# A change to a kernel

A Trainium2 kernel in raw Bass. Each change is traced through the code before it is run; then its result is given, and at the end why.

## The inputs

The reference program's inputs, by name, type and shape:

~~~text
x: float32 [6250, 64]
src: int32 [200000]
dst: int32 [200000]
edge_attr_8: float32 [200000, 8]
edge_attr_9: float32 [200000, 9]
L0_gnn_W_in: float32 [64, 64]
L0_gnn_b_in: float32 [64]
L0_gnn_W_l: float32 [3, 64, 128]
L0_gnn_b_l: float32 [3, 64]
L0_gnn_gamma_l: float32 [3, 64]
L0_gnn_beta_l: float32 [3, 64]
L1_gnn_W1: float32 [81, 128]
L1_gnn_b1: float32 [128]
L1_gnn_W2: float32 [128, 128]
L1_gnn_b2: float32 [128]
L1_gnn_W3: float32 [128, 64]
L1_gnn_b3: float32 [64]
L1_gnn_U1: float32 [128, 128]
L1_gnn_ub1: float32 [128]
L1_gnn_ln1_g: float32 [128]
L1_gnn_ln1_b: float32 [128]
L1_gnn_U2: float32 [128, 64]
L1_gnn_ub2: float32 [64]
L1_gnn_ln2_g: float32 [64]
L1_gnn_ln2_b: float32 [64]
L1_gnn_G: float32 [128, 64]
L1_gnn_gb: float32 [64]
~~~

## The kernel

This version passes the check below. Parts that the changes do not touch are left out, as marked.

~~~python
from contextlib import ExitStack
import concourse.bass as bass
from concourse import mybir
F32 = mybir.dt.float32
BF16 = mybir.dt.bfloat16
FP16 = mybir.dt.float16
I32 = mybir.dt.int32
U32 = mybir.dt.uint32
ALU = mybir.AluOpType
ACT = mybir.ActivationFunctionType
AX = mybir.AxisListType
P = 128
N_NODES, D, HID = 6250, 64, 128
N_EDGES, N_ATTR, LAYERS = 200000, 17, 3
J = -(-N_NODES // P)
# ... lines 16 to 20 left out
SLOTS = 4
# ... lines 22 to 36 left out
ET = EPAD // P
WD = 6
WB = -(-P // WD)
LAST_WD = (P - (WB - 2) * WD) // 2
BLOCKS = 5
WQ = BLOCKS * WB
WG = -(-J // BLOCKS)
NW = WQ * WG
WT = 2
WE = WT * P
GE = 8
EROWS = EPAD // GE - P // GE + 1
WCOLS = WD * J
# ... lines 50 to 63 stand in the diff
READ_AT = 16
RING = 4
BODIES = J // RING
LGROUPS = BODIES + 1
PARTS = 3
FIRST_COLS = PARTS * (D + 1)
HALVES = (0, (J + 1) // 2), ((J + 1) // 2, J)
MAX_RANGE = 40.0
NORM_MAX = 8.0
LN_EPS = 1e-5
SUM_EPS = 1e-30
LEAST_SUM = 1e-18
END_GROUPS = [(0, 7), (7, 7), (14, 7), (21, 7), (28, 7), (35, 7), (42, 4), (46, 3)]
# ... lines 77 to 94 left out
def build(nc, x_in, dst_in, prev_in, first_in, src_in, rows_in, attr_in, w_in, v_in, out):
    with ExitStack() as ctx:
        def sb(name, shape, dt=F32):
            return ctx.enter_context(nc.sbuf_tensor(name, shape, dt))
# ... lines 99 to 107 left out
        count_d = nc.dram_tensor("count_d", (J, P, J * P), FP16).ap()
        weights = sb("weights", [P, W_TOTAL])
        rowvec = sb("rowvec", [P, V_TOTAL])
        ident = sb("ident", [P, P])
        neg_ident = sb("neg_ident", [D, D])
        ones = sb("ones", [P, P])
        shift = sb("shift", [P, P])
        wrap = sb("wrap", [P, P])
        upto = sb("upto", [P, P])
        src_all = sb("src_all", [P, ET + SLOTS * TB], I32)
        xres = sb("xres", [P, J, D])
        hbuf = sb("hbuf", [P, J, D])
        ybuf = sb("ybuf", [P, J, D])
        wide = sb("wide", [P, J, P])
        ends = sb("ends", [P, J, P])
        mean, var, rstd, end_tile, end_f, start_f, has, degree = (sb(n, [P, J]) for n in (
            "mean", "var", "rstd", "end_tile", "end_f", "start_f", "has", "degree"))
        end_idx = sb("end_idx", [P, J], I32)
        stage = sb("stage", [P, 2, GT, P])
        stageT = sb("stageT", [P, 2, GT * P])
        idx = sb("idx", [P, SLOTS, TB], I32)
        m_idx = sb("m_idx", [P, LOOP, TB], I32)
        win_no, win_base = sb("win_no", [P, WG], I32), sb("win_base", [P, WG])
        lane_i, lane_f, step_22, lane_block = sb("lane_i", [P, 1], I32), sb("lane_f", [P, 1]), sb("step_22", [P, BLOCKS - 1], I32), sb("lane_block", [P, 8])
        win_last, win_tile, win_edge, win_after = (sb(n, [P, WG]) for n in ("win_last", "win_tile", "win_edge", "win_after"))
        win_int = sb("win_int", [P, WG], I32)
# ... lines 134 to 140 stand in the diff
        extreme = sb("extreme", [P, 2 * D])
        w3T = extreme[0:D, :]
        diag = sb("diag", [P, 2 * D])
        bound = sb("bound", [P, LAYERS * D])
        peak = sb("peak", [P, 4])
        shift_c = sb("shift_c", [P, D])
        use_counts = sb("use_counts", [P, 1], I32)
        arena = sb("arena", [P, 20368])
        def carve(at, n, parts=P):
            return arena[0:parts, at:at + n]
        rows = carve(0, BODY).rearrange("p (k t f) -> p k t f", k=SLOTS, t=TB)
        outrow = carve(2048, BODY).rearrange("p (k t f) -> p k t f", k=SLOTS, t=TB)
        segmask = carve(4096, BODY).rearrange("p (k e) -> p k e", k=SLOTS)
        scan = carve(6144, BODY + 1)
        top = carve(8208, BODY + 1, D)
        bufA = carve(10272, BODY).rearrange("p (k e) -> p k e", k=SLOTS)
        bufB = carve(12320, BODY).rearrange("p (k e) -> p k e", k=SLOTS)
        attrT = carve(14368, BODY, N_ATTR).rearrange("p (k e) -> p k e", k=SLOTS)
        slots_at = 0
        def ring(n, parts=P):
            nonlocal slots_at
            slots_at += n * BE
            return carve(slots_at - n * BE, n * BE, parts).rearrange("p (k e) -> p k e", k=n)
# ... lines 164 to 166 left out
        m_out = carve(slots_at, OUT_RING * TB * ROW).rearrange("p (k t f) -> p k t f", k=OUT_RING, t=TB)
        of_h, of_rows = (carve(n * J * ROW, J * ROW).rearrange("p (j f) -> p j f", j=J) for n in range(2))
        hT = wide[0:D + 2, :, :].rearrange("p j f -> p (j f)")
        drop_l, keep_l, dst_l, prev_l = (carve(n * ET, ET) for n in range(4))
        dst_l, prev_l = dst_l.bitcast(I32), prev_l.bitcast(I32)
        first_squares = carve(4 * ET, J * D).rearrange("p (j d) -> p j d", j=J)
        WIN_AT = 4 * ET + J * D
        win_rows = carve(WIN_AT, WG * P, WQ).bitcast(I32).rearrange("p (c e) -> p c e", c=WG)
        win_upto = carve(WIN_AT + WG * P, WG * P, WQ).rearrange("p (c e) -> p c e", c=WG)
        iota_i = carve(WIN_AT + 2 * WG * P, WCOLS).bitcast(I32)
        key_hi = [carve(4 * ET + n * WE, WE, WQ).bitcast(I32).rearrange("p (i e) -> p i e", i=WT) for n in range(2)]
        firsts = carve(16416, ET).bitcast(I32)
        win_edges = wide[0:WQ, :, :].rearrange("p j f -> p (j f)")[:, 0:2 * WG * WE].bitcast(I32)
        win_dst, win_src = (win_edges.rearrange("p (g i two e) -> p g i two e", g=WG, i=WT, two=2)[:, :, :, n, :]
                            for n in range(2))
        key_a, key_b = (ends[0:WQ, :, :].rearrange("p j f -> p (j f)")[:, n * WG * WE:(n + 1) * WG * WE]
                        .rearrange("p (g i e) -> p g i e", g=WG, i=WT) for n in range(2))
# ... lines 184 to 198 stand in the diff
        first_sums = wide[:, :, 0:D + 1]
        over_wide = wide[:, :, :].rearrange("p j f -> p (j f)")
        parts = [flat.bitcast(BF16).rearrange("p (a c) -> p a c", a=J)
                 for flat in (carve(at, J * PARTS * D // 2), over_wide[:, 0:J * PARTS * D // 2])]
        last_shift = diag[:, 0:D]
        ps = ctx.enter_context(nc.psum_tensor("ps", [P, 8, 512], F32))
        xT = [ps[:, k, :] for k in range(SLOTS)]
        back = [ps[:, SLOTS + k, :] for k in range(SLOTS)]
        m_in, m_term, m_back = ([ps[:, b + k, :] for k in range(n)] for b, n in ((0, 2), (2, TERM_RING), (2 + TERM_RING, 2)))
        def W(name):
            a, r, c = W_COLS[name]
            return weights[0:r, a:a + c]
        def V(name, a=0, n=None):
            s, c = V_COLS[name]
            return rowvec[:, s + a:s + a + (c if n is None else n)]
# ... lines 214 to 232 left out
        hot_ready, win_counted, block_part, block_free, bank_free = (sem(n) for n in (
            "hot_ready", "win_counted", "block_part", "block_free", "bank_free"))
        src_hot_ready, act_hot_ready, square_ready = (sem(n) for n in ("src_hot_ready", "act_hot_ready", "square_ready"))
        block_stored = [sem(f"block_stored{r}") for r in range(2)]
        block_loaded = [sem(f"block_loaded{r}") for r in range(RING)]
        exp_in, exp_done, rest_ready, part_done, parts_ready, block_used, sums_read = (sem(n) for n in (
            "exp_in", "exp_done", "rest_ready", "part_done", "parts_ready", "block_used", "sums_read"))
# ... lines 240 to 244 left out
        either = iter([hot_ready, win_counted, block_part, block_free, bank_free, src_hot_ready, act_hot_ready, square_ready,
# ... lines 246 to 302 left out
        def tiles(k):
            return (0, 1) if isinstance(k, int) and k == 0 else (RING * k - RING + 1, RING)
        def of_tiles(t, k):
            a, n = tiles(k)
            return t[:, bass.ds(a, n)] if len(t.shape) == 2 else t[:, bass.ds(a, n), :]
        def late_block(l, k, b):
            first = (l - 1) * J + (0 if isinstance(k, int) and k == 0 else b - RING + 1)
# ... lines 310 to 321 left out
        def _(sp):
# ... lines 323 to 341 left out
            def store_rows(e, c, i):
                for k in range(SLOTS):
                    sp.wait_ge(e.out_ready, SLOTS * c + k + 1 + SLOTS)
                    sp.dma_start(edge_rows[bass.ds(i * BODY + k * BE, BE), :].rearrange("(t p) f -> p t f", p=P),
# ... lines 346 to 348 left out
            def by_edges():
# ... lines 350 to 355 left out
                with sp.Fori(0, LAYERS) as l:
                    with sp.Fori(0, NB) as i:
                        c = l * NB + i
                        for k in range(SLOTS):
                            sp.wait_ge(e0.fall_done, SLOTS * c + k + 1)
                            sp.dma_start(segmask[0:D, k, :],
                                         drop_d[:, bass.ds((i + 1) * BODY + k * BE, BE)].partition_broadcast(D))\
# ... lines 363 to 368 left out
                with sp.Fori(0, NG) as g:
                    sp.wait_ge(node_used, G_TABLE + g + 3)
                    sp.dma_start(p_rows[:, bass.ds(g * GT, GT), :], wide[:, bass.ds(g * GT, GT), :]).then_inc(p_stored, DMA)
                load_hT(NG)
            def by_counts():
                def store_block(j, r, n):
                    sp.wait_ge(block_part, PAIRS * (j + 1))
                    sp.dma_start(count_d[bass.ds(j, 1), :, :].rearrange("o p c -> (o p) c"),
# ... lines 377 to 383 left out
                def load_block(l, k, b):
                    r, n, i = late_block(l, k, b)
                    sp.wait_ge(block_used, max(J + RING, J + i + 1) if isinstance(i, int) else J + i + 1)
                    sp.dma_start(blocks[r].rearrange("p a d -> p (a d)"),
                                 count_d[bass.ds(i - (l - 1) * J, 1), :, :].rearrange("o p c -> (o p) c"))\
# ... lines 389 to 408 left out
            def load_mask(s, k):
                sp.dma_start(m_mask[:, k, :], keep_d[:, bass.ds(s * BE, BE)].partition_broadcast(P))\
                  .then_inc(e1.mask_loaded[k], DMA)
            def load_attr(s, k):
                sp.dma_start(m_attr[:, k, :], attr_in[:, bass.ds(s * BE, BE)]).then_inc(e1.attr_loaded[k], DMA)
# ... lines 414 to 429 left out
            def store_rows_of(s, k):
                sp.wait_ge(e1.out_ready, 2 * (s + 1))
                sp.dma_start(scan_rows[bass.ds(s * BE, BE), :].rearrange("(t p) f -> p t f", p=P), m_out[:, k, :, :])\
                  .then_inc(e1.stored[k], DMA)
            def move_slot(s, k):
                late = not isinstance(s, int)
# ... lines 436 to 452 left out
            for i, (a, n) in enumerate(END_GROUPS):
# ... lines 454 to 457 left out
        def _(pool):
            for t in (ident, neg_ident, shift, wrap):
                pool.memset(t[:, :], 0.0).then_inc(consts, 1)
            for t in (ones, upto):
# ... lines 462 to 465 left out
            pool.iota(step_22[:, :], [[WB, BLOCKS - 1]], base=WB, channel_multiplier=0).then_inc(ids_ready, 1)
            pool.iota(step_i[:, :], [[P // GE, WT]], base=0, channel_multiplier=0).then_inc(ids_ready, 1)
            pool.iota(iota_i[:, :], [[1, WCOLS]], base=0, channel_multiplier=0).then_inc(ids_ready, 1)
# ... lines 469 to 476 left out
            for c in range(WG):
                pool.indirect_dma_start(win_rows[:, c, :], None, dst_tiles,
                                        bass.IndirectOffsetOnAxis(ap=win_int[0:WQ, c:c + 1].bitcast(U32), axis=0))\
                    .then_inc(win_fetched, DMA)
            pool.wait_ge(gran_known, 1)
            for g in range(WG):
                for n in range(WT):
                    to = 2 * (g * WE + n * P)
                    pool.indirect_dma_start(win_edges[:, to:to + 2 * P], None, rows_in,
                                            bass.IndirectOffsetOnAxis(ap=gran[0:WQ, g, n:n + 1].bitcast(U32), axis=0))\
                        .then_inc(gran_fetched[g // 2], DMA)
            def gather(e, c, i, table, width):
                for k in range(SLOTS):
                    pool.wait_ge(e.xt_done, SLOTS * c + k + 1)
                    pool.tensor_copy(idx[:, k, :], src_all[:, bass.ds(i * (SLOTS * TB) + k * TB, TB)])\
# ... lines 492 to 494 left out
                    for t in range(TB):
                        pool.indirect_dma_start(rows[:, k, t, 0:width], None, table,
                                                bass.IndirectOffsetOnAxis(ap=idx[:, k, t:t + 1].bitcast(U32), axis=0))\
                            .then_inc(e.gathered[k // 2], DMA)
            def fetch_end(j, fetched):
                pool.indirect_dma_start(ends[:, j, :], None, edge_rows,
                                        bass.IndirectOffsetOnAxis(ap=end_idx[:, j:j + 1].bitcast(U32), axis=0))\
# ... lines 502 to 505 left out
            with pool.If_eq(counts, 0):
                pool.wait_ge(tile_known, 1)
                for j in range(J):
                    pool.indirect_dma_start(wide[:, j, :].bitcast(I32), None, dst_tiles,
                                            bass.IndirectOffsetOnAxis(ap=end_idx[:, j:j + 1].bitcast(U32), axis=0))\
# ... lines 511 to 525 left out
            def gather_rows(i, k, tiles_of):
# ... lines 527 to 530 left out
                for t in range(tiles_of):
                    pool.indirect_dma_start(m_rows[:, k, t, :], None, p_tab,
                                            bass.IndirectOffsetOnAxis(ap=m_idx[:, k, t:t + 1].bitcast(U32), axis=0))\
# ... lines 534 to 541 left out
            for i, (a, n) in enumerate(END_GROUPS):
                for j in range(a, a + n):
                    pool.indirect_dma_start(of_rows[:, j, :], None, scan_rows,
                                            bass.IndirectOffsetOnAxis(ap=end_idx[:, j:j + 1].bitcast(U32), axis=0))\
                        .then_inc(rows_fetched[i], DMA)
        @block.tensor
        def _(pe):
# ... lines 549 to 556 left out
            def multiply(n, s, width, products, slots):
                pe.wait_ge(node_copied, n + 3)
                pe.wait_ge(node_used, n + 3 - slots)
                bank = 4 + 2 * s if slots == 2 else 4
                for w, cols in products:
                    per = 512 // cols
                    for t in range(GT):
                        last = pe.matmul(ps[:, bank + t // per, (t % per) * cols:(t % per + 1) * cols],
                                         stageT[0:width, s, t * P:(t + 1) * P], w, start=True, stop=True)
                    bank += 2
# ... lines 567 to 591 left out
            for g in range(WG):
# ... lines 593 to 595 left out
                for n, key in enumerate((key_a, key_b)):
                    for i in range(WT):
                        last = pe.transpose(ps[:, 4 + 2 * (g % 2) + n, i * WQ:(i + 1) * WQ], key[:, g, i, :], ident[0:WQ, 0:WQ])
# ... lines 599 to 602 left out
            pe.matmul(ps[:, 1, 0:P], ones[:, :], diag[:, :], start=True, stop=True).then_inc(ext_spread, 1)
            pe.matmul(ps[:, 2, 0:1], ones[:, :], peak[:, 3:4], start=True, stop=True).then_inc(ext_spread, 1)
            def layer_product(l):
                node_phase(l * NG + G_LAYER, 2 * D, [(weights[:, bass.ds(l * D + W_COLS["w_l"][0], D)], D)])
            def by_edges():
# ... lines 608 to 614 left out
                with pe.Fori(0, LAYERS) as l:
                    with pe.Fori(0, NB) as i:
# ... lines 617 to 630 left out
                        for k in range(SLOTS):
# ... lines 632 to 634 left out
                            for t in range(TB):
                                o = k * BE + t * P + 1
                                pe.transpose(back[k][:, t * P:t * P + D], top[:, o:o + P], ident[0:D, 0:D])
                                last = pe.transpose(back[k][:, t * P + D:(t + 1) * P], scan[0:D, o:o + P], ident[0:D, 0:D])
                            last.then_inc(e0.back_done, 1)
                    layer_product(l)
                node_phase(G_TABLE, D, [(W("W1x"), HID)], turned=D + 2)
                pe.wait_ge(node_used, G_TABLE + NG + 2)
                pe.sem_inc(node_turned, G_AFTER - G_TABLE - NG)
                pe.sem_inc(node_product, G_AFTER - G_TABLE - NG)
            def by_counts():
                def block_sums(block, bank, rhs, a0=0, a1=J):
                    for a in range(a0, a1):
                        last = pe.matmul(ps[:, bank, 0:rhs.shape[2]], blocks[block][:, a, :], rhs[:, a, :],
                                         start=(a == 0), stop=(a == J - 1), skip_group_check=True)
                    if a1 == J:
# ... lines 651 to 667 stand in the diff
                    pe.wait_ge(block_part, PAIRS * (j + 1))
                    pe.wait_ge(sums_read, j + 1)
                def late_wait(l, k, b):
                    r, n, i = late_block(l, k, b)
                    pe.wait_ge(sums_read, max(J + 2, J + i - 1) if isinstance(i, int) else J + i - 1)
                    pe.wait_ge(block_loaded[r], DMA * n)
                def late_sums(l, k, b):
                    late_wait(l, k, b)
                    r, _, _ = late_block(l, k, b)
                    block_sums(r, r, parts[l - 1])
                def turn_tiles(l, k):
                    n = G_TILES + (l - 1) * LGROUPS + k
                    pe.wait_ge(node_staged, n + 1)
# ... lines 681 to 693 left out
                def turn_table(k):
                    pe.wait_ge(table_staged, k + 1)
                    if not isinstance(k, int) or k > 0:
# ... lines 697 to 701 left out
                def multiply_table(k):
                    pe.wait_ge(table_copied, k + 1)
                    if not isinstance(k, int) or k > 0:
# ... lines 705 to 709 left out
                def body(l, k, begun=0):
                    late = l == LAYERS - 1 and not (isinstance(k, int) and k == 1)
# ... lines 712 to 738 left out
                def open_layer(l, cut):
                    firsts = [(0, 0)] + [(1, b) for b in range(RING - 1)]
                    pe.wait_ge(parts_ready, PARTS + 2 * l + BODIES - 1)
                    for n, (k, b) in enumerate(firsts):
# ... lines 743 to 752 left out
                pe.sem_inc(win_counted, WSLOTS)
                for k in range(WB):
                    count_window(0, k)
                pe.wait_ge(parts_ready, 2 + PARTS)
                with pe.Fori(0, J // 2) as i:
                    for r in range(2):
                        j = 2 * i + r
                        for k in range(WB):
# ... lines 761 to 763 left out
                            if k in SUMS_AT:
                                n = SUMS_AT.index(k)
# ... lines 766 to 770 left out
                pe.matmul(ps[:, 3, 0:J], ones[:, :], degree[:, :], start=True, stop=True).then_inc(ends_summed, 1)
# ... lines 772 to 795 left out
            def hidden_in(s, k, lap, tiles_of=TB):
                x = m_in[k % 2]
                pe.wait_ge(e1.attr_loaded[k % ATTR_RING], DMA * ((LOOP // ATTR_RING) * lap + k // ATTR_RING + 1))
                if not isinstance(lap, int) or s >= 2:
# ... lines 800 to 867 left out
            for i, (a, n) in enumerate(END_GROUPS):
# ... lines 869 to 871 left out
        def _(act):
            def copy_turned(n, s, width, **func):
                act.wait_ge(node_turned, n + 1)
                act.wait_ge(node_product, n + 1)
                act.activation(stageT[0:width, s, :], ps[0:width, 2 * s:2 * s + 2, :].rearrange("p b c -> p (b c)")[:, 0:GT * P],
                               **(func or {"func": ACT.Copy})).then_inc(node_copied, 1)
# ... lines 878 to 885 left out
            def copy_out(e, c):
                act.wait_ge(e.out_free, c + 1)
                for k in range(SLOTS):
                    act.wait_ge(e.back_done, c * SLOTS + k + 1 + SLOTS)
                    act.activation(outrow[:, k, :, :].rearrange("p t f -> p (t f)"), back[k], ACT.Copy)\
                        .then_inc(e.out_ready, 1)
            act.sem_inc(node_copied, 2)
            junk = ends[:, :, :].rearrange("p j f -> p (j f)")
            act.wait_ge(firsts_loaded, DMA)
            act.wait_ge(afters_ready, 1)
            for n, g in enumerate(range(DVE_SEARCHES, WG)):
                if n >= 4:
                    act.wait_ge(win_searched, n - 3)
                act.activation(junk[:, (n % 4) * ET:(n % 4 + 1) * ET], firsts, ACT.Sign, bias=win_after[:, g:g + 1],
                               accum_out=win_tile[:, g:g + 1]).then_inc(win_searched, 1)
            sqrt(NORM_IN)
# ... lines 902 to 910 stand in the diff
                act.activation(ends[:, :, D:P], ends[:, :, D:P], ACT.Ln).then_inc(ln_done, 1)
                node_phase(l * NG + G_LAYER, 2 * D)
                sqrt(NORM_L + l)
            def fold():
                act.wait_ge(w3_turned, 1)
                act.activation(w3T, ps[0:D, 7, 0:P], ACT.Copy).then_inc(w3_copied, 1)
            def by_edges():
                def search(j):
                    if j >= 4:
                        act.wait_ge(nodes_searched, j - 3)
                    act.activation(junk[:, (j % 4) * ET:(j % 4 + 1) * ET], firsts, ACT.Sign, bias=after_node[:, j:j + 1],
                                   accum_out=sign_sum[:, j:j + 1]).then_inc(nodes_searched, 1)
# ... lines 923 to 940 left out
                for g in range(NG):
                    if g >= 1:
                        act.wait_ge(hT_stored, g * DMA)
                    copy_turned(G_TABLE + g, g % 2, D + 2, func=ACT.Relu)
                    act.wait_ge(node_copied, G_TABLE + g + 3)
                    act.dma_start(hT_d[:, g * GT * P:(g + 1) * GT * P], stageT[0:D + 2, g % 2, :]).then_inc(hT_stored, DMA)
                act.wait_ge(node_product, G_TABLE + NG + 2)
                act.sem_inc(sd_ready, NORM_END - NORM_P - 1)
                act.sem_inc(node_copied, G_AFTER - G_TABLE - NG)
            def by_counts():
                act.sem_inc(block_free, 2)
                act.sem_inc(bank_free, PAIRS)
                def exponential(l, out):
                    for n, (a, b) in enumerate(HALVES):
                        act.wait_ge(exp_in, 2 * l + n + 1)
                        act.activation(ends[:, a:b, 0:D], ybuf[:, a:b, :], ACT.Exp)
                        act.activation(out[:, a:b, 0:D], ybuf[:, a:b, :], ACT.Exp).then_inc(exp_done, 1)
                    for n, (a, b) in enumerate(HALVES):
# ... lines 959 to 965 stand in the diff
                        two, wd = 2 + 2 * (m % 3), WD if m < PAIRS - 1 else LAST_WD
                        act.wait_ge(win_counted, WB * j + 2 * (m + 1) + WSLOTS)
                        act.activation(blocks[r][:, :, 2 * m * WD:2 * m * WD + 2 * wd].rearrange("p a (w d) -> p a w d", w=2),
                                       ps[:, two:two + 2, 0:wd * J].rearrange("p w (d a) -> p a w d", a=J), ACT.Copy)\
# ... lines 970 to 994 stand in the diff
                    act.wait_ge(floored, 2 + (l - 1) * LGROUPS + k)
                    sums = of_tiles(ends, k)[:, :, D:P]
                    act.sem_inc(alone, 1)
                    act.activation(sums, sums, ACT.Ln).then_inc(ln_done, 1)
                def copy_tiles(l, k):
                    n, cols = G_TILES + (l - 1) * LGROUPS + k, tiles(k)[1] * P
                    act.wait_ge(node_turned, n + 1)
                    act.wait_ge(node_product, n + 2)
                    act.activation(stageT[:, 0, 0:cols], ps[:, 4, 0:cols], ACT.Copy).then_inc(node_copied, 1)
                def copy_table(k):
                    cols = tiles(k)[1] * P
                    act.wait_ge(table_turned, k + 1)
                    if not isinstance(k, int) or k > 0:
                        act.wait_ge(table_product, k)
                    if not isinstance(k, int) or k > 0:
                        act.wait_ge(hT_stored, DMA * k)
                    act.activation(stageT[0:D + 2, 1, 0:cols], ps[0:D + 2, 7, 0:cols], ACT.Relu).then_inc(table_copied, 1)
                    act.wait_ge(table_copied, k + 1)
                    act.sem_inc(alone, 1)
                    act.dma_start(hT_d[:, bass.ds(tiles(k)[0] * P, cols)], stageT[0:D + 2, 1, 0:cols]).then_inc(hT_stored, DMA)
# ... lines 1015 to 1028 left out
                def tiles_part(k):
                    act.wait_ge(rest_ready, 2 * 2 + k + 1)
                    act.sem_inc(alone, 1)
                    act.activation(of_tiles(parts[1], k)[:, :, D:2 * D], of_tiles(ybuf, k), ACT.Copy).then_inc(part_done, 1)
                def body(l, k):
                    copy_tiles(l, k - 1)
                    if l == LAYERS - 1 and not (isinstance(k, int) and k == 1):
# ... lines 1036 to 1084 left out
            def second_silu(s, k):
                act.wait_ge(e1.w2_done, s + 1)
                act.activation(m_term[k % TERM_RING], m_term[k % TERM_RING], ACT.Silu, bias=W("b2")).then_inc(e1.silu2_done, 1)
            def rows_out(s, k, lap):
                for h in range(2):
                    act.wait_ge(e1.back_done, 2 * s + h + 1)
                    if h == 0 and (not isinstance(lap, int) or s >= OUT_RING):
                        act.wait_ge(e1.stored[k % OUT_RING], DMA * ((LOOP // OUT_RING) * lap + k // OUT_RING))
                    act.activation(m_out[:, k % OUT_RING, BACK_HALF * h:BACK_HALF * (h + 1), :].rearrange("p t f -> p (t f)"),
                                   m_back[h][:, 0:BACK_HALF * ROW], ACT.Copy).then_inc(e1.out_ready, 1)
# ... lines 1095 to 1114 left out
            def keep_h(q):
                act.wait_ge(h_multiplied, q + 1)
                n = min(4 * q + 4, J) - 4 * q
                if n > 2:
                    act.activation(of_h[:, 4 * q:4 * q + 4, :].rearrange("p (b t) f -> p b (t f)", b=2),
                                   ps[:, 2 * (q % 2):2 * (q % 2) + 2, 0:2 * ROW], ACT.Copy).then_inc(h_kept, 1)
                else:
                    act.activation(of_h[:, 4 * q:4 * q + n, :].rearrange("p t f -> p (t f)"),
                                   ps[:, 2 * (q % 2), 0:n * ROW], ACT.Copy).then_inc(h_kept, 1)
            def square_u(i, a, n):
                act.wait_ge(u_ready, i + 1)
                act.activation(ends[:, a:a + n, :], of_rows[:, a:a + n, 0:HID], ACT.Square).then_inc(u_squared, 1)
            def square_v(i, a, n):
                act.wait_ge(v_added, i + 1)
                act.activation(hbuf[:, a:a + n, :], ybuf[:, a:a + n, :], ACT.Square).then_inc(v_squared, 1)
            def roots(n, u, v):
                act.wait_ge(var_ready, NORM_END + n)
                for i, r, x in ((u, rstd, var), (v, start_f, mean)):
                    if i is not None:
                        at, size = END_GROUPS[i]
                        last = act.activation(r[:, at:at + size], x[:, at:at + size], ACT.Sqrt)
                last.then_inc(sd_ready, 1)
            def gates(i0, i1):
                act.wait_ge(u_ready, i1)
                a, b = END_GROUPS[i0][0], sum(END_GROUPS[i1 - 1])
                part = of_rows[:, a:b, HID:ROW]
                act.activation(part, part, ACT.Sigmoid).then_inc(gate_done, 1)
            def hidden_update(i, n):
# ... lines 1143 to 1145 left out
                act.activation(stageT[:, i % 2, 0:n * P], ps[:, 4:6, :].rearrange("p b c -> p (b c)")[:, 0:n * P], ACT.Silu,
                               scale=W("ln1_g"), bias=W("ln1_b")).then_inc(u_done, 1)
            for q in range(KEEP_UNITS):
                keep_h(q)
            for i, (a, n) in enumerate(END_GROUPS):
# ... lines 1151 to 1162 left out
        def _(dve):
# ... lines 1164 to 1170 left out
            def per_node(a, n):
                return a.unsqueeze(2).to_broadcast([P, a.shape[1], n])
            def per_feature(a, reps):
                return a.unsqueeze(1).to_broadcast([P, reps, a.shape[1]])
            def center(link, a):
# ... lines 1176 to 1179 left out
                link(dve.tensor_tensor(a, a, m.unsqueeze(2).to_broadcast([r, n, width]), ALU.subtract))
# ... lines 1181 to 1193 left out
            def group(buf, g):
                return buf[:, bass.ds(g * GT, GT), :]
            def product(bank, cols):
                return ps[:, bank:bank + 2, :].rearrange("p b c -> p (b c)")[:, 0:GT * cols]\
                    .rearrange("p (t c) -> p t c", c=cols)
            def node_phase(n0, stage_group, use_group, square=None):
# ... lines 1200 to 1202 left out
                def use(g, s):
                    dve.wait_ge(node_product, n0 + g + 3)
                    use_group(g, s).then_inc(node_used, 1)
                    if square:
# ... lines 1207 to 1210 left out
                        dve.tensor_reduce(var[:, bass.ds(g * GT, GT)], group(squared, g), AX.X, ALU.add).then_inc(squares_summed, 1)
# ... lines 1212 to 1237 left out
            link(dve.scalar_tensor_tensor(wide_by, lane_no, -float(WB), lane_f[:, :], ALU.mult, ALU.add))
            link(dve.tensor_scalar(wide_by, wide_by, float(WB - 1), float(WD - LAST_WD), ALU.is_ge, ALU.mult))
            link(dve.scalar_tensor_tensor(wide_by, lane_no, float(WB * WD - P), wide_by, ALU.mult, ALU.add))
# ... lines 1241 to 1266 left out
            to = win_edge[0:WQ, :]
            link(dve.tensor_tensor(win_upto, win_rows, win_last[0:WQ, :].unsqueeze(2).to_broadcast([WQ, WG, P]), ALU.is_le))
            link(dve.tensor_reduce(to, win_upto, AX.X, ALU.add))
            link(dve.scalar_tensor_tensor(to, win_tile[0:WQ, :], float(P), to, ALU.mult, ALU.add))
            link(dve.tensor_copy(win_int[0:WQ, :], to))
            link(dve.tensor_scalar(win_int[0:WQ, :], win_int[0:WQ, :], GE.bit_length() - 1, None, ALU.logical_shift_right))
            link(dve.tensor_copy(to, win_int[0:WQ, :]))
            link(dve.tensor_tensor(gran_f[0:WQ, :, :], to.unsqueeze(2).to_broadcast([WQ, WG, WT]),
                                   step_f[0:WQ, :].unsqueeze(1).to_broadcast([WQ, WG, WT]), ALU.add))
            dve.tensor_copy(gran[0:WQ, :, :], gran_f[0:WQ, :, :]).then_inc(gran_known, 1)
            dve.wait_ge(sd_ready, NORM_IN)
            in_link(dve.reciprocal(rstd[:, :], rstd[:, :]))
            dve.wait_ge(loaded, LOADS * DMA)
            node_phase(G_IN, lambda g, s: dve.tensor_tensor(stage[:, s, :, 0:D], group(ybuf, g),
                                                            per_node(rstd[:, bass.ds(g * GT, GT)], D), ALU.mult),
                       lambda g, s: dve.tensor_tensor(group(hbuf, g), product(4 + 2 * s, D), per_feature(V("b_in"), GT), ALU.add))
            dve.sem_inc(h_ready, 1)
            link(dve.tensor_copy(iota_s[:, :, :], iota_i[:, 0:P].unsqueeze(2).to_broadcast([P, P, HOT_COLS])))
            dve.wait_ge(edges_loaded, 2 * DMA)
            link(dve.tensor_tensor(keep_l, dst_l, prev_l, ALU.not_equal))
            dve.tensor_scalar(drop_l, keep_l, -BIG, None, ALU.mult).then_inc(masks_ready, 1)
# ... lines 1288 to 1294 stand in the diff
            by_layer = bound[:, :].rearrange("p (l d) -> p l d", l=LAYERS)
            link(dve.scalar_tensor_tensor(babs, beta, -1.0, beta, ALU.mult, ALU.max))
            link(dve.scalar_tensor_tensor(by_layer, by_layer, NORM_MAX, babs, ALU.mult, ALU.add))
            link(dve.tensor_scalar(bound[:, :], bound[:, :], 0.5, None, ALU.mult))
            link(dve.memset(peak[:, :], 0.0))
            link(dve.tensor_reduce(peak[:, 1:2], bound[:, :], AX.X, ALU.max))
            link(dve.tensor_scalar(peak[:, 1:2], peak[:, 1:2], 0.5 * MAX_RANGE, None, ALU.is_gt))
            for g in range(WG):
                dve.wait_ge(gran_fetched[g // 2], min(2, WG - g // 2 * 2) * WT * DMA)
                hi = key_hi[g % 2]
                link(dve.tensor_scalar(hi, win_src[:, g, :, :], 7, None, ALU.logical_shift_right))
                link(dve.scalar_tensor_tensor(key_a[:, g, :, :], win_dst[:, g, :, :], float(J), hi, ALU.mult, ALU.add))
                link(dve.scalar_tensor_tensor(key_b[:, g, :, :], hi, -float(P), win_src[:, g, :, :], ALU.mult, ALU.add))
                dve.tensor_scalar(key_a[:, g, :, :], key_a[:, g, :, :], win_base[0:WQ, g:g + 1], None, ALU.subtract)\
                    .then_inc(keys_ready, 1)
            last_dst = win_dst[:, :, WT - 1, P - 1:P].rearrange("p g o -> p (g o)")
            link(dve.scalar_tensor_tensor(win_edge[0:WQ, :], last_dst, -float(WD), win_last[0:WQ, :], ALU.add, ALU.is_le))
            link(dve.tensor_reduce(peak[0:WQ, 0:1], win_edge[0:WQ, :], AX.X, ALU.max))
# ... lines 1313 to 1331 left out
            def center_update():
                link = Chain(centered, center_link.n)
                for a in (W("UGx")[:, 0:HID], W("UGa")[:, 0:HID], W("U2"), V("ub2")):
                    center(link, a.unsqueeze(1))
# ... lines 1336 to 1354 left out
            link(dve.tensor_scalar(rstd[:, 1:2], ps[:, 2, 0:1], 0.0, None, ALU.is_equal))
# ... lines 1356 to 1371 left out
            def layer_tail(l):
                link = Chain(chain["l"], l * LAYER_LINKS)
                bias = rowvec[:, bass.ds(l * D + V_COLS["b_l"][0], D)]
                def stage_group(g, s):
                    dve.tensor_copy(stage[:, s, :, 0:D], group(hbuf, g))
                    return dve.tensor_tensor(stage[:, s, :, D:2 * D], group(ends, g)[:, :, 0:D],
                                             per_node(has[:, bass.ds(g * GT, GT)], D), ALU.mult)
                node_phase(l * NG + G_LAYER, stage_group,
                           lambda g, s: dve.tensor_tensor(group(ybuf, g), product(4 + 2 * s, D), per_feature(bias, GT), ALU.add),
# ... lines 1381 to 1386 left out
                for name, op in (("gamma", ALU.mult), ("beta", ALU.add)):
                    row = rowvec[:, bass.ds(l * D + V_COLS[name][0], D)]
# ... lines 1389 to 1394 left out
            def by_edges():
# ... lines 1396 to 1451 left out
                def stage_h(g, s):
                    dve.tensor_copy(stage[:, s, :, D:D + 2], group(deg_one, g))
                    return dve.tensor_tensor(stage[:, s, :, 0:D], group(ybuf, g), per_node(rstd[:, bass.ds(g * GT, GT)], D), ALU.mult)
# ... lines 1455 to 1463 left out
            def by_counts():
                def make_parts(l, out):
# ... lines 1466 to 1470 left out
                    for n, (a, b) in enumerate(HALVES):
                        dve.wait_ge(exp_done, 2 * l + n + 1)
                        dve.tensor_tensor(ybuf[:, a:b, :], ends[:, a:b, 0:D], part[0][:, a:b, :], ALU.subtract).then_inc(rest_ready, 1)
                    for n, (a, b) in enumerate(HALVES):
                        dve.wait_ge(part_done, 2 * l + n + 1)
                        dve.tensor_tensor(part[2][:, a:b, :], ybuf[:, a:b, :], part[1][:, a:b, :], ALU.subtract).then_inc(parts_ready, 1)
                def read_first_sums(j, r):
                    dve.wait_ge(block_used, j + 1 + RING)
                    dve.tensor_reduce(first_sums[:, bass.ds(j, 1), :].rearrange("p o d -> p (o d)"),
                                      ps[:, r % 2, 0:FIRST_COLS].rearrange("p (n d) -> p d n", n=PARTS), AX.X, ALU.add)\
                        .then_inc(sums_read, 1)
                def counted_ends():
# ... lines 1483 to 1486 left out
                    link(dve.tensor_tensor_scan(start_f[:, :], ones[:, 0:J], end_tile[:, :], 0.0, ALU.mult, ALU.add))
                    link(dve.tensor_tensor(end_f[:, :], end_f[:, :], start_f[:, :], ALU.add))
                    last_edges(link)
                def aggregate_first():
                    link = Chain(chain["agg"])
                    dve.wait_ge(sums_read, J + 2)
                    dve.tensor_scalar(ends[:, :, D:P], first_sums[:, :, 0:D], LEAST_SUM, None, ALU.max).then_inc(floored, 1)
                    link(dve.tensor_scalar(has[:, :], first_sums[:, :, D], 1.0, None, ALU.min))
                    dve.tensor_copy(degree[:, :], first_sums[:, :, D]).then_inc(degrees_known, 1)
                    dve.wait_ge(ln_done, 1)
                    link(dve.tensor_tensor(ends[:, :, 0:D], ends[:, :, D:P], per_feature(shift_c[:, :], J), ALU.add))
                    link(dve.scalar_tensor_tensor(shift_c[:, :], shift_c[:, :], 0.5, bound[:, 0:D], ALU.mult, ALU.add))
                    link(dve.scalar_tensor_tensor(last_shift, shift_c[:, :], 0.5, bound[:, D:2 * D], ALU.mult, ALU.add))
                    dve.sem_inc(alone, 1)
                def source_hots(j, b):
# ... lines 1502 to 1524 stand in the diff
                dve.wait_ge(keys_copied, 2 * WG)
                make_parts(0, first_parts)
                dve.sem_inc(sums_read, 2)
                source_hots(0, 0)
                one_hots(0)
                one_hots(1)
# ... lines 1531 to 1537 stand in the diff
                dve.wait_ge(ends_summed, 1)
                counted_ends()
                layer_tail(0)
                make_parts(1, parts[0])
                center_update()
                shifts = (None, shift_c[:, :], last_shift)
                def read_sums(l, k, b):
                    r, _, i = late_block(l, k, b)
                    dve.wait_ge(block_used, RING + J + i + 1)
                    dve.tensor_reduce(ends[:, bass.ds(i - (l - 1) * J, 1), D:P].rearrange("p o d -> p (o d)"),
                                      ps[:, r, 0:PARTS * D].rearrange("p (n d) -> p d n", n=PARTS), AX.X, ALU.add)\
                        .then_inc(sums_read, 1)
                def floor_sums(l, k):
                    dve.wait_ge(sums_read, J + 2 + (l - 1) * J + RING * k + 1)
                    sums = of_tiles(ends, k)[:, :, D:P]
                    dve.tensor_scalar(sums, sums, LEAST_SUM, None, ALU.max).then_inc(floored, 1)
# ... lines 1554 to 1605 left out
                def stage_table(link, k):
# ... lines 1607 to 1610 left out
                    if not isinstance(k, int) or k > 0:
# ... lines 1612 to 1622 left out
                def body(link, l, k):
# ... lines 1624 to 1627 left out
                    if l == LAYERS - 1 and not (isinstance(k, int) and k == 1):
# ... lines 1629 to 1701 left out
            def next_idx(s, k):
                dve.wait_ge(e1.in_done, s + 2 + ROW_RING)
                dve.tensor_copy(m_idx[:, k:k + 2, :].rearrange("p k t -> p (k t)"),
                                src_all[:, bass.ds((s + LOOP) * TB, 2 * TB)]).then_inc(e1.idx_ready, 1)
            def scan_slot(s, k, lap):
                dve.wait_ge(e1.mask_loaded[k], DMA * (lap + 1))
                dve.wait_ge(e1.silu2_done, s + 1)
                if not isinstance(lap, int) or s >= SCAN_RING:
                    dve.wait_ge(e1.back_done, 2 * (s - SCAN_RING + 1))
                if isinstance(lap, int) and s == 0:
# ... lines 1712 to 1738 left out
            def variances(u, v):
                if v is not None:
# ... lines 1741 to 1744 left out
                if u is not None:
# ... lines 1746 to 1750 left out
            def inverses(step, u, v):
                dve.wait_ge(sd_ready, NORM_END + step)
                for i, r in ((u, rstd), (v, start_f)):
                    if i is not None:
# ... lines 1755 to 1761 left out
            def finish(i, a, n):
# ... lines 1763 to 1766 left out
                dve.wait_ge(gate_done, 1 + sum(i >= i1 for _, i1 in GATES_AT.values()))
                link(dve.tensor_tensor(v, v, of_rows[:, a:a + n, HID:ROW], ALU.mult))
                dve.tensor_tensor(xres[:, a:a + n, :], xres[:, a:a + n, :], v, ALU.add).then_inc(y_ready, 1)
            for i, (a, n) in enumerate(END_GROUPS):
# ... lines 1771 to 1790 left out
def kernel(**inputs):
# ... lines 1792 to 1818 left out
    for name, (at, r, c) in W_COLS.items():
        w[:r, at:at + c] = parts[name]
# ... lines 1821 to 1834 left out
~~~

## The check

Each version is built for the chip and then run in the instruction-level simulator with its race detector on. The run must end, and the outputs must be finite and agree with the reference within bounds. A version can fail by a data race, a semaphore race, a deadlock, NaN or inf, wrong values, a read of memory that it has not written, or a refusal by the build. The simulator fills memory that was never written with NaN and refuses most reads of bytes that still belong to an earlier tile.

## Change 1, to the kernel above

~~~diff
--- before.py
+++ after.py
@@ -50,14 +50,13 @@
 DVE_SEARCHES = 5
 WSLOTS = 4
 PAIRS = WB // 2
-ACT_AT = 11, 15, 19
-ACT_HOTS = len(ACT_AT)
 BATCH = WB // 2
 HOT_COLS = BATCH * WT
-HOT_RING = BATCH
-HOT_LEAD = HOT_RING - 2
-BATCH_LEAD = 2
-DVE_HOTS = WB * WT - ACT_HOTS
+HOT_SLOTS = (PAIRS + 1) // 2
+SLOT_OF = [u % (HOT_SLOTS - 1) if u < PAIRS - 1 else HOT_SLOTS - 1 for u in range(PAIRS)]
+BATCH_AT = BATCH // 2
+TILES = 2 * WT
+KEY_UNIT = 2.0 ** -10
 NO_DST = 1 << 20
 LAST_OF_BANK = [max(m for m in range(PAIRS) if m % 3 == n) + 1 for n in range(3)]
 SUMS_AT = range(4, 22, 2)
@@ -134,7 +133,6 @@
         gran_f, gran = sb("gran_f", [P, WG, WT]), sb("gran", [P, WG, WT], I32)
         step_i, step_f = sb("step_i", [P, WT], I32), sb("step_f", [P, WT])
         node_no, after_node, sign_sum = (sb(n, [P, J]) for n in ("node_no", "after_node", "sign_sum"))
-        iota_w = sb("iota_w", [P, WCOLS], FP16)
         zero_row = sb("zero_row", [1, ROW])
         deg_one = sb("deg_one", [P, J, 2])
         w_fold = sb("w_fold", [P, ROW])
@@ -184,15 +182,15 @@
         BLK = J * P
         at = RING * BLK // 2
         blocks = [carve(r * BLK // 2, BLK // 2).bitcast(FP16).rearrange("p (a d) -> p a d", a=J) for r in range(RING)]
-        keyT_a = carve(at, WT * NW).rearrange("p (i w) -> p i w", i=WT)
-        keyT_b = carve(at + WT * NW, WT * NW // 2).bitcast(BF16).rearrange("p (w i) -> p w i", i=WT)
-        hot_at = at + WT * NW + WT * NW // 2
-        hot_a = carve(hot_at, HOT_RING * WT * WCOLS // 2).bitcast(BF16).rearrange("p (s i c) -> p s i c", s=HOT_RING, i=WT)
+        keyT_a = carve(at, WT * NW // 2).bitcast(FP16).rearrange("p (w i) -> p w i", i=WT)
+        keyT_b = carve(at + WT * NW // 2, WT * NW // 2).bitcast(BF16).rearrange("p (w i) -> p w i", i=WT)
+        hot_at = at + WT * NW
+        hot_a = carve(hot_at, HOT_SLOTS * TILES * WCOLS // 2).bitcast(BF16).rearrange("p (s c n) -> p s c n", s=HOT_SLOTS, n=TILES)
+        iota_w = carve(20368 - TILES * WCOLS // 2, TILES * WCOLS // 2).bitcast(FP16).rearrange("p (c n) -> p c n", n=TILES)
         hot_b = [t.bitcast(BF16).rearrange("p (c n) -> p c n", n=HOT_COLS)
                  for t in (carve(2 * BLK // 2 + J * FIRST_COLS // 2 + 1, HOT_COLS * P // 2),
                            stageT[:, :, :].rearrange("p s c -> p (s c)")[:, 0:HOT_COLS * P // 2])]
         over_stage = stage[:, :, :, :].rearrange("p s t f -> p (s t f)")
-        squares = [over_stage[:, n * (WCOLS // 2):(n + 1) * (WCOLS // 2)].bitcast(BF16) for n in range(2)]
         iota_s = over_stage[:, 2 * GT * P - HOT_COLS * P // 2:2 * GT * P].bitcast(BF16).rearrange("p (c n) -> p c n", n=HOT_COLS)
         first_parts = carve(2 * BLK // 2, J * FIRST_COLS // 2 + 1).bitcast(BF16)[:, 0:J * FIRST_COLS]\
             .rearrange("p (a c) -> p a c", a=J)
@@ -651,17 +649,15 @@
                         last.then_inc(block_used, 1)
                 def count_window(j, k):
                     w = WB * j + k
-                    bank, slot, b = 2 + 2 * (k // 2 % 3) + k % 2, k % HOT_RING, k // BATCH
+                    bank, slot, b = 2 + 2 * (k // 2 % 3) + k % 2, SLOT_OF[k // 2], k // BATCH
                     if k % BATCH == 0:
                         pe.wait_ge(src_hot_ready, 2 * j + b + 1)
                     if k % 2 == 0:
                         m = k // 2
                         pe.wait_ge(bank_free, PAIRS * j + (PAIRS + m - 2 if m >= 3 else LAST_OF_BANK[m]))
-                    pe.wait_ge(hot_ready, DVE_HOTS * j + WT * (k + 1) - sum(at <= k for at in ACT_AT))
-                    if k in ACT_AT:
-                        pe.wait_ge(act_hot_ready, ACT_HOTS * j + ACT_AT.index(k) + 1)
+                        pe.wait_ge(hot_ready, PAIRS * j + m + 1)
                     for i in range(WT):
-                        last = pe.matmul(ps[:, bank, 0:WCOLS], hot_b[b][:, :, (k % BATCH) * WT + i], hot_a[:, slot, i, :],
+                        last = pe.matmul(ps[:, bank, 0:WCOLS], hot_b[b][:, :, (k % BATCH) * WT + i], hot_a[:, slot, :, (k % 2) * WT + i],
                                          start=(i == 0), stop=(i == WT - 1))
                     last.then_inc(win_counted, 1)
                 def first_sums_ready(j):
@@ -902,9 +898,9 @@
             node_phase(G_IN, D, func=ACT.Relu)
             for g in range(WG):
                 act.wait_ge(keys_turned, g + 1)
-                for n, out in enumerate((keyT_a, keyT_b.rearrange("p w i -> p i w"))):
-                    act.activation(out[:, :, g * WQ:(g + 1) * WQ],
-                                   ps[:, 4 + 2 * (g % 2) + n, 0:WT * WQ].rearrange("p (i w) -> p i w", i=WT), ACT.Copy)\
+                for n, (out, unit) in enumerate(((keyT_a, KEY_UNIT), (keyT_b, 1.0))):
+                    act.activation(out[:, g * WQ:(g + 1) * WQ, :].rearrange("p w i -> p i w"),
+                                   ps[:, 4 + 2 * (g % 2) + n, 0:WT * WQ].rearrange("p (i w) -> p i w", i=WT), ACT.Copy, scale=unit)\
                         .then_inc(keys_copied, 1)
             def layer_product(l):
                 act.wait_ge(floored, l + 1)
@@ -959,7 +955,7 @@
                         act.wait_ge(rest_ready, 2 * l + n + 1)
                         each = out.shape[2] // PARTS
                         act.activation(out[:, a:b, each:each + D], ybuf[:, a:b, :], ACT.Copy).then_inc(part_done, 1)
-                def fill_block(j, r, last=False):
+                def fill_block(j, r):
                     act.wait_ge(block_free, j + 1)
                     act.wait_ge(block_used, j + RING - 1)
                     for m in range(PAIRS):
@@ -970,25 +966,11 @@
                             .then_inc(block_part, 1)
                         act.wait_ge(block_part, PAIRS * j + m + 1)
                         act.sem_inc(bank_free, 1)
-                        ahead = 2 * m + HOT_LEAD
-                        if ahead in ACT_AT:
-                            one_hot(j, ahead)
-                def one_hot(j, k):
-                    at = ACT_AT.index(k)
-                    n = ACT_HOTS * j + at
-                    act.wait_ge(win_counted, WB * j + k + 1 - HOT_RING + WSLOTS)
-                    if at == 0:
-                        act.wait_ge(act_hot_ready, n)
-                    act.activation(squares[at % 2], iota_w[:, :], ACT.Square, scale=-1.0,
-                                   bias=keyT_a[:, WT - 1, bass.ds(WB * j + k, 1)]).then_inc(square_ready, 1)
-                    act.wait_ge(square_ready, n + 1)
-                    act.activation(hot_a[:, k % HOT_RING, WT - 1, :], squares[at % 2], ACT.Relu, scale=-1.0, bias=ones[:, 0:1])\
-                        .then_inc(act_hot_ready, 1)
                 exponential(0, first_parts)
                 with act.Fori(0, J // 2) as i:
                     for r in range(2):
                         fill_block(2 * i + r, r)
-                fill_block(J - 1, 0, last=True)
+                fill_block(J - 1, 0)
                 layer_product(0)
                 exponential(1, parts[0])
                 def log(l, k):
@@ -1288,7 +1270,7 @@
             dve.wait_ge(masks_ready, 1)
             dve.tensor_scalar(keep_l, keep_l, -1.0, 1.0, ALU.mult, ALU.add).then_inc(masks_ready, 1)
             link(dve.tensor_scalar(win_base[:, :], win_base[:, :], float(J), None, ALU.mult))
-            link(dve.tensor_copy(iota_w[:, :], iota_i[:, :]))
+            link(dve.tensor_scalar(iota_w[:, :, :], iota_i[:, :].unsqueeze(2).to_broadcast([P, WCOLS, TILES]), KEY_UNIT, None, ALU.mult))
             link(dve.scalar_tensor_tensor(bound[:, :], V("gamma"), -1.0, V("gamma"), ALU.mult, ALU.max))
             babs = ybuf[:, 0:LAYERS, :]
             beta = V("beta").rearrange("p (l d) -> p l d", l=LAYERS)
@@ -1502,23 +1484,26 @@
                     keys = keyT_b[:, bass.ds(WB * j + BATCH * b, BATCH), :].rearrange("p w i -> p (w i)")
                     dve.tensor_tensor(hot_b[b], iota_s[:, :, :], keys.unsqueeze(1).to_broadcast([P, P, HOT_COLS]),
                                       ALU.is_equal).then_inc(src_hot_ready, 1)
-                def one_hots(j, sums=None):
-                    for k in range(WB):
-                        w, slot = WB * j + k, k % HOT_RING
-                        if k % 2 == 0 and not (isinstance(w, int) and w + 2 <= HOT_RING):
-                            dve.wait_ge(win_counted, w + 2 - HOT_RING + WSLOTS)
-                        if k == BATCH - BATCH_LEAD:
+                def one_hots(j, sums=None, last=False):
+                    for u in range(PAIRS):
+                        same = [v for v in range(PAIRS) if SLOT_OF[v] == SLOT_OF[u]]
+                        back = u - max(v for v in same if v < u) if u > min(same) else u + PAIRS - max(same)
+                        if u > min(same) or not isinstance(j, int) or j > 0:
+                            dve.wait_ge(win_counted, WB * j + 2 * (u - back + 1) + WSLOTS)
+                        if u == BATCH_AT:
                             if not isinstance(j, int) or j > 0:
                                 dve.wait_ge(win_counted, WB * j + WSLOTS)
                             source_hots(j, 1)
-                        if k == WB - BATCH_LEAD:
-                            dve.wait_ge(win_counted, WB * j + BATCH + WSLOTS)
-                            source_hots(j + 1, 0)
-                        if k == READ_AT and sums is not None:
+                        if u == READ_AT // 2 and sums is not None:
                             read_first_sums(j - 2, sums)
-                        for t in range(WT - (k in ACT_AT)):
-                            dve.tensor_scalar(hot_a[:, slot, t, :], iota_w[:, :], keyT_a[:, t, bass.ds(w, 1)], None, ALU.is_equal)\
-                                .then_inc(hot_ready, 1)
+                        pair_hots(j, u)
+                    if not last:
+                        dve.wait_ge(win_counted, WB * j + BATCH + WSLOTS)
+                        source_hots(j + 1, 0)
+                def pair_hots(j, u):
+                    keys = keyT_a[:, bass.ds(WB * j + 2 * u, 2), :].rearrange("p w i -> p (w i)")
+                    dve.tensor_tensor(hot_a[:, SLOT_OF[u], :, :], iota_w[:, :, :],
+                                      keys.unsqueeze(1).to_broadcast([P, WCOLS, TILES]), ALU.is_equal).then_inc(hot_ready, 1)
                 dve.wait_ge(masks_stored, 6 * DMA)
                 for n in range(PARTS):
                     dve.memset(first_parts[:, :, n * (D + 1) + D], float(n == 0)).then_inc(parts_ready, 1)
@@ -1531,7 +1516,7 @@
                 with dve.Fori(1, J // 2) as i:
                     for r in range(2):
                         one_hots(2 * i + r, r)
-                one_hots(J - 1, 0)
+                one_hots(J - 1, 0, last=True)
                 read_first_sums(J - 2, 1)
                 read_first_sums(J - 1, 0)
                 aggregate_first()
~~~

### Trace

1. The diff, in order.
 - Constants: the ACT_* and HOT_* lead names go; HOT_SLOTS, SLOT_OF, BATCH_AT, TILES and KEY_UNIT come.
 - The `iota_w` tensor goes and becomes an arena carve of FP16 `[P, 294, 4]`.
 - `keyT_a` turns FP16 `(w i)`; `hot_a` becomes `(s c n)`; `squares` goes.
 - PE `count_window`: slot, `hot_ready` count and rhs index change, and the `act_hot_ready` wait goes.
 - ACT: the key copy gains `scale=unit`; `one_hot` is removed from `fill_block`.
 - DVE: `iota_w` is scaled; `one_hots` goes by pairs and `pair_hots` is added; the last call skips `source_hots(J, 0)`.

2. Sizes. J=49, WB=22, LAST_WD=4, PAIRS=11, BATCH=11, WCOLS=294, WQ=110, WG=10, NW=1100. HOT_SLOTS=6. SLOT_OF is 0,1,2,3,4,0,1,2,3,4,5. BLK=6272, so `at`=12544 words. `keyT_a` takes 12544..13644, `keyT_b` 13644..14744, and `hot_a` (6*4*294/2=3528 words) 14744..18272. `iota_w` (588 words) takes 19780..20368. `hot_b[0]` starts at 6272+4777+1=11050 and ends at 12458. None of these overlap, and the arena end is met exactly. SBUF use shrinks with the separate tensor.

3. Does `hot_a` or `iota_w` collide with early arena data? EPAD is in left-out lines; with whole bodies of 2048 edges, ET is 1568. Then `firsts` spans 16416..17984 and lies under `hot_a`, and it is read by the ACT Sign searches. DVE writes `hot_a` only after `dve.wait_ge(keys_copied, 2 * WG)`, and ACT increments that after the searches in its own FIFO. `iota_w` lies above `firsts`. `iota_i` is 11968..12262, away from the destination. The early carves printed end below 19780.

4. Could later data overwrite `iota_w` too soon? Its last read is `pair_hots(48, 10)`. The `parts` carve ends at 12544+4704=17248. Count-path block reloads wait for `block_used` of at least J+RING, which follows the last windows and so the last `hot_ready`. The message rings are carved in left-out lines, and some of their loads are not printed. The printed lines show no write there during layer 0.

5. Key precision. `iota_w` holds n*2^-10 for n up to 293; those integers have at most 9 bits and 2^-10 is a normal fp16, so each is exact. A key K in 0..293 scaled the same way is exact too. Integers above 2048 may round, but never down into 0..293; negative ones stay negative. A padding destination `NO_DST`=2^20 gives 2^20*49/1024=50176, below fp16's 65504. Equality is preserved without inf. `keyT_b` keeps unit 1.0. The Trainium skill gives ACTIVATE as func(scale*in+bias) with fp32 inside, so the scale is applied before the narrowing.

6. Layout. The key copy writes `out[:, g*WQ:(g+1)*WQ, :].rearrange("p w i -> p i w")`, matching the PSUM view `(i w)`; each is `[P, 2, 110]`. `pair_hots` takes two windows flattened `(w i)`, so column n = 2*(w offset)+i. PE reads `(k % 2) * WT + i`: k=11, i=1 gives n=3, in pair 5. This agrees, since PE's k and the 2*u of `pair_hots` both count from WB*j. The moving operand has 294 elements at step 4 against 128 stationary columns, and 294 is under 512. Both `tensor_tensor` inputs are fp16 in SBUF across all 128 partitions, with output `[P, 294, 4]` bf16. The operands are legal.

7. Hot counts. DVE increments `hot_ready` once per pair. PE waits `PAIRS*j+m+1` on even k: j=0,k=0 waits 1; j=1,k=10 waits 17; j=48,k=20 waits 539=49*11. The odd window is covered by the same pair. ACT no longer writes `hot_a`, so dropping `act_hot_ready` leaves no unguarded producer.

8. Slot reuse. `win_counted` has base 4. For u=5, j=0: same=[0,5], back=5, wait 2*1+4=6, so windows 0 and 1 are done. For u=9: wait 14, windows 0..9 done, and slot 4's reader pair 4 ends at window 9. For u=0, j=1: back=0+11-5=6, wait 22-10+4=16, so 12 windows are done, which covers pair 5 (windows 10, 11). For u=4, j=1: wait 22-2+4=24, so 20 windows are done and pair 9 is covered. For u=10, j=1: back=11, wait 26, so all 22 are done. With j=0, u=0..4 and 10 are first uses. In the `Fori` the same formulas hold with symbolic j. Every overwrite waits for its readers.

9. Source hots. `source_hots(j, 1)` at u=5 waits WB*j+4, all windows of j-1, so `hot_b[1]` is free. PE needs it at k=11 with `src_hot_ready` 2j+2, and pair 5's hot follows on DVE. `source_hots(j+1, 0)` waits WB*j+11+4, the end of batch 0's readers. Increments run (0,0),(0,1),(1,0),...,(48,1), 98 in all; PE's last wait is 2*48+2=98. Omitting (49,0) starves nothing printed.

10. Can DVE and PE wait in a ring? PE at window w needs hots of its own pair. DVE before that pair waits only for windows of earlier pairs or the previous block. The end-of-block wait needs window 10 of j, whose pair 5 has already been issued, as have pairs 6..10. `read_first_sums(j-2)` stays at u=8, the old k=16. ACT `fill_block(j)` waits `block_used` j+3, the same value that read needs, and PE cannot move past the banks of block j until that fill begins. PE's wait `sums_read` j+1 is met by the read of j-2 with base 2. The removed ACT squares had waits of their own; ACT now waits on strictly less. No cycle appears.

11. PSUM banks: `bank` and the `bank_free` wait are untouched, and ACT drains pairs in order as before. `iota_s` stays in `stage`; removing `squares` only frees bytes. At the end ACT writes `parts[0]` over `keyT_a` and `hot_a` after `floored`, which DVE issues after `sums_read` J+2, and so after every window and hot.

12. Weighing: precision, layout, slot reuse and counts all close by number. The riskiest access is DVE rewriting `hot_a` slot 0 at u=0 of the next block. It is closed by `dve.wait_ge(win_counted, WB * j + 2 * (u - back + 1) + WSLOTS)`. What remains is the unprinted use of words 19780..20368. The forecast is a pass.

Verdict before the run: it passes the check (chance of passing: 83 in 100).

### Result

The version passed the check. It also gave the right result on a Trainium2 chip.

## Why change 1 passed

A near version failed with a data race:

~~~text
RaceCondition: Single-core race (core 0)
WRITE(arena) without proper synchronization with prior op WRITE(arena) which is DVE instruction #824, but this WRITE is only synchronized with DVE instructions through #823. The current op is SDMA packets on HWDGE queue of SP (qSPDynamicHW) engines 0,1,2,3,4,5,6,7,8,9,10,11,12,13,14,15 (#66 on engine 0).
Prior Instruction I-7493 : DVE TensorTensor wait:S[win_counted]>=1071 out=[dt.bfloat16@arena_set+22100:[[40736, 128], [1, 2816]]] in=[dt.bfloat16@stage_set+768:[[3584, 128], [1, 2816]], dt.bfloat16@arena_set+29444:[[40736, 128], [0, 128], [1, 22]]] op=AluOpType.is_equal  update:S[src_hot_ready]++1
[cut]
~~~

From that version to this one:

~~~diff
--- before.py
+++ after.py
@@ -1485,5 +1485,5 @@
                     dve.tensor_tensor(hot_b[b], iota_s[:, :, :], keys.unsqueeze(1).to_broadcast([P, P, HOT_COLS]),
                                       ALU.is_equal).then_inc(src_hot_ready, 1)
-                def one_hots(j, sums=None):
+                def one_hots(j, sums=None, last=False):
                     for u in range(PAIRS):
                         same = [v for v in range(PAIRS) if SLOT_OF[v] == SLOT_OF[u]]
@@ -1498,6 +1498,7 @@
                             read_first_sums(j - 2, sums)
                         pair_hots(j, u)
-                    dve.wait_ge(win_counted, WB * j + BATCH + WSLOTS)
-                    source_hots(j + 1, 0)
+                    if not last:
+                        dve.wait_ge(win_counted, WB * j + BATCH + WSLOTS)
+                        source_hots(j + 1, 0)
                 def pair_hots(j, u):
                     keys = keyT_a[:, bass.ds(WB * j + 2 * u, 2), :].rearrange("p w i -> p (w i)")
@@ -1516,5 +1517,5 @@
                     for r in range(2):
                         one_hots(2 * i + r, r)
-                one_hots(J - 1, 0)
+                one_hots(J - 1, 0, last=True)
                 read_first_sums(J - 2, 1)
                 read_first_sums(J - 1, 0)
~~~

The easiest place to break is the hand-over of `hot_b[0]` after the last block. It spans words 11050 to 12458, inside `blocks[3]` (9408 to 12544), which SP reloads for the later layers after `sp.wait_ge(block_used, ...)`.

In the near version `one_hots(J - 1, 0)` ended with `source_hots(j + 1, 0)`. The message matches it: 22*48 + 11 + 4 = 1071, output at 22100/2 = word 11050, and keys at bf16 element 29444, which is window 1078, the first of a block 49 that does not exist. No matmul reads that result and no `hot_ready` increment follows it. PE's last hot wait, and thus the `block_used` that SP awaits, covers DVE only through #823, likely the last `pair_hots`. SP's write, likely the load of `blocks[3]`, is therefore unordered with #824.

`if not last:` with `one_hots(J - 1, 0, last=True)` removes that write. The earlier kernel issued the same extra write at `k == WB - BATCH_LEAD`, which is 20. The hot columns of windows 20 and 21 followed it on DVE, and PE waited for their `hot_ready`, so it was covered. The deciding rule comes from the message and the code: a semaphore wait orders only the DVE work up to the increment it observes.

The trace in hindsight. The forecast was right. Steps 5 to 8 supply most of its support: exact scaled keys, column layout, `hot_ready` reaching 539, and slot waits 6, 14, 16, 24 and 26, all of which recount correctly. Step 9 reached the decisive omission but tested it only for starvation ("starves nothing printed"). It did not ask what the extra write would hit, and step 2 did not compare `hot_b[0]` with `blocks[3]`. Step 12 named slot 0 reuse as the riskiest access instead. Step 3 inferred ET from left-out lines, and steps 4 and 12 left words 19780 to 20368 open; the pass settles that doubt for the simulator, and the correct result on the chip found no harm in that run.

To carry over. When a prefetch moves behind the last signalled instruction of a loop body, check its final, unused trip: which later owner shares its bytes, and whether any wait of that owner covers an increment issued at or after the write.
